# A change to a kernel

A Trainium2 kernel in raw Bass. Each change is traced through the code before it is run; then its result is given, and at the end why.

## The inputs

From the reference program:

~~~python
kernel_name = 'mk_sandwich_d2_jaxref_r4_3179f4'
~~~

The reference program's inputs, by name, type and shape:

~~~text
L0_attn_x: float32 [2, 1024, 1024]
L0_attn_Win: float32 [128, 1024]
L0_attn_bin: float32 [128]
L0_attn_ln1_w: float32 [4, 128]
L0_attn_ln1_b: float32 [4, 128]
L0_attn_phz_re: float32 [4, 128]
L0_attn_phz_im: float32 [4, 128]
L0_attn_lc_re: float32 [4, 128]
L0_attn_lc_im: float32 [4, 128]
L0_attn_sc_lin: float32 [4, 128]
L0_attn_ln2_w: float32 [4, 128]
L0_attn_ln2_b: float32 [4, 128]
L0_attn_W1: float32 [4, 512, 128]
L0_attn_b1: float32 [4, 512]
L0_attn_W2: float32 [4, 128, 512]
L0_attn_b2: float32 [4, 128]
L0_attn_lnl_w: float32 [128]
L0_attn_lnl_b: float32 [128]
L0_attn_Wout: float32 [1024, 128]
L0_attn_bout: float32 [1024]
L0_ffn_w1q: float32 [2752, 256]
L0_ffn_a1: float32 [2, 1024]
L0_ffn_b1: float32 [2752, 2]
L0_ffn_w3q: float32 [2752, 256]
L0_ffn_a3: float32 [2, 1024]
L0_ffn_b3: float32 [2752, 2]
L0_ffn_w2q: float32 [1024, 688]
L0_ffn_a2: float32 [2, 2752]
L0_ffn_b2: float32 [1024, 2]
L1_attn_Wq: float32 [1024, 1024]
L1_attn_Wkv: float32 [1024, 512]
L1_attn_Wo: float32 [1024, 1024]
L1_attn_bo: float32 [1024]
L1_ffn_W_org: float32 [1024, 1024]
L1_ffn_lora_down: float32 [8, 1024, 64]
L1_ffn_lora_up: float32 [8, 64, 1024]
L1_ffn_lora_keys: float32 [8, 128]
L1_ffn_Wq: float32 [128, 1024]
~~~

## The kernel

This version passes the check below. Parts that the changes do not touch are left out, as marked.

~~~python
from contextlib import ExitStack
import numpy as np
import concourse.bass as bass
from concourse import mybir
F32 = mybir.dt.float32
F32R = mybir.dt.float32r
ACT = mybir.ActivationFunctionType
ALU = mybir.AluOpType
AX = mybir.AxisListType.X
MUL, ADD, SUB = ALU.mult, ALU.add, ALU.subtract
NT = 16
D = 1024
EPS = 1e-5
FH = 2752
# ... lines 15 to 21 left out
class Sig:
    def __init__(self, k, name, by=1, of=None, n=0):
        self.s = of.s if of else k.ctx.enter_context(k.nc.semaphore("s_" + name))
        self.by, self.n = by, n + (of.n if of else 0)
    def __call__(self, n):
        return self.s, (self.n + n) * self.by
class Own:
    def __init__(self, sig):
        self.e, self.s, self.n = None, sig.s, 0
# ... lines 31 to 37 left out
    def wait(self, n=None):
        self.e.wait_ge(self.s, self.n if n is None else n)
class K:
    def __init__(self, nc, ctx, io, out):
        self.nc, self.ctx, self.io, self.out = nc, ctx, io, out
        self.PS = ctx.enter_context(nc.psum_tensor("PS", [128, 4096], F32))
        self.cst = ctx.enter_context(nc.sbuf_tensor("cst", [128, 128 + 128 + 128 + 8], F32))
        self.ident = self.cst[:, 0:128]
        self.cmat = self.cst[:, 128:256]
        self.ones = self.cst[:, 256:384]
        self.onediv = self.cst[:, 384:385]
        self.maskw = ctx.enter_context(nc.sbuf_tensor("maskw", [128, 512], F32))
        self.small = self.maskw[:, 0:384].rearrange("p (t n) -> p t n", t=8)
        self.mhalf = ctx.enter_context(nc.sbuf_tensor("mhalf", [128, 16], F32))
        self.cst_in = Sig(self, "cst_in", 16)
        self.mh = Sig(self, "mh")
        self.mine = {e: Own(Sig(self, "own_" + e)) for e in ("act", "dve")}
        self.bar = Sig(self, "bar")
        self.scr = [nc.dram_tensor(f"scr{i}", (NT * 128, D), F32, kind="Internal").ap() for i in range(7)]
        self.sum_d = nc.dram_tensor("sum_d", (128, 512), F32, kind="Internal").ap()
        self.rec_d = nc.dram_tensor("rec_d", (128, 512), F32, kind="Internal").ap()
        self.ctxT = nc.dram_tensor("ctxT", (D, NT * 128), F32, kind="Internal").ap()
        self.ldx = [Sig(self, f"ldx{i}", 16) for i in range(4)]
        self.stx = [Sig(self, f"stx{i}", 16) for i in range(4)]
        self.sty = [Sig(self, f"sty{i}", 16) for i in range(4)]
        (self.y_var, self.y_rs, self.y_nm, self.y_yn, self.x_add, self.x_var, self.x_rs, self.x_nm, self.x_xn) = self.sigs(
            "", "y_var y_rs y_nm y_yn x_add x_var x_rs x_nm x_xn")
        self.used = {"T": 0, "x": [0] * 4, "y": [0] * 4}
        self.extra = [0] * 4
    def sigs(self, pre, names):
        return [Sig(self, pre + n) for n in names.split()]
# ... lines 69 to 78 stand in the diff
        self.x_src, self.x_dst, self.xn_dst = x_src, x_dst, xn_dst
        self.nx, self.ny, self.per = len(xs), ny or len(ys), per
        self.T = k.used["T"]
        self.x0, self.y0, self.extra = list(k.used["x"]), list(k.used["y"]), list(k.extra)
        k.used["T"] += NT
        for t in range(NT):
            k.used["x"][t % self.nx] += 1
            if xn_dst is not None:
                k.used["y"][t % self.ny] += 1
    def places(self, t):
        return self.x0[t % self.nx] + t // self.nx + 1
    def loaded(self, t):
        return self.k.ldx[t % self.nx](self.places(t) + self.extra[t % self.nx])
    def stores(self, t):
        return self.y0[t % self.ny] + t // self.ny + 1
    def small(self, t, at=0):
        return self.k.small[:, (self.T + t) % 8, 24 * at:24 * at + 24]
    def sp_load(self, e, t):
        k, i = self.k, t % self.nx
        if t >= self.nx:
            e.wait_ge(*k.stx[i](self.places(t) - 1))
            if self.xn_dst is not None:
                e.wait_ge(*k.x_xn(self.xn(t - self.nx)))
        e.dma_start(self.xs[i], self.x_src[128 * t:128 * t + 128, :]).then_inc(k.ldx[i].s, 16)
    def xn(self, t):
        return self.T + t + 1
# ... lines 105 to 108 left out
    def sp_store_xn(self, e, t):
        k, i = self.k, t % self.ny
        e.wait_ge(*k.x_xn(self.xn(t)))
# ... lines 112 to 133 left out
    def add(self, e, t):
        k, i = self.k, t % self.nx
        e.wait_ge(*k.y_yn(self.T + t + 1))
        e.wait_ge(*self.loaded(t))
        e.tensor_tensor(self.xs[i], self.xs[i], self.ys[t % len(self.ys)], ADD).then_inc(k.x_add.s, 1)
    def dve_x(self, e, own, t):
        e.wait_ge(*self.k.x_add(self.T + t + 1))
        self.stats(e, own, self.xs[t % self.nx], self.small(t, 1), self.k.x_var)
    def dve_x_nm(self, e, t):
        k, s = self.k, self.small(t, 1)
        e.wait_ge(*k.x_rs(self.T + t + 1))
# ... lines 145 to 150 left out
    def pool_x(self, e, t):
        k, s = self.k, self.small(t, 1)
        e.wait_ge(*k.x_var(self.T + t + 1))
        e.tensor_tensor(s[:, 15:16], s[:, 14:15], k.mhalf[:, 0:1], ALU.pow).then_inc(k.x_rs.s, 1)
    def act_y(self, e, t, y):
# ... lines 156 to 162 left out
        e.activation(self.ys[t % len(self.ys)], y, ACT.Identity, scale=s[:, 15:16], bias=s[:, 16:17]).then_inc(k.y_yn.s, 1)
    def act_x(self, e, t):
        k, s = self.k, self.small(t, 1)
        e.wait_ge(*k.x_nm(self.T + t + 1))
        e.activation(self.ys[t % len(self.ys)], self.xs[t % self.nx], ACT.Identity, scale=s[:, 15:16],
                     bias=s[:, 16:17]).then_inc(k.x_xn.s, 1)
# ... lines 169 to 177 left out
class StageA:
    def __init__(self, k, x_src, x_dst, xn_dst):
        self.k, self.x_src = k, x_src
        nc = k.nc
        with ExitStack() as ctx:
            def sb(name, shape, dt=F32):
                return ctx.enter_context(nc.sbuf_tensor("a_" + name, shape, dt))
# ... lines 185 to 205 left out
        self.ldx = k.ldx
# ... lines 207 to 215 left out
        self.then = None
        self.cos_at, self.conv_at = {}, {}
        self.plan()
        self.tail = Tail(k, [x[:, :] for x in self.xin], self.ys, x_src, x_dst, xn_dst, ny=2, per=4)
# ... lines 220 to 235 left out
    def plan(self):
# ... lines 237 to 250 left out
        for t in range(NT):
# ... lines 252 to 257 left out
            before = t - (2 if t < 8 else 1)
# ... lines 259 to 271 left out
        before = "phase", 1
        for level in range(7):
            add("dve", (2.1, 2.1, 2.1, 2.1, 2.4, 2.8, 3.5)[level], ("tabs", level), before)
            before = "tabs", level
        for level, l in ((7, 0), (7, 2), (8, 0), (8, 2), (9, 0), (9, 1), (9, 2), (9, 3)):
            add("act", {7: 1.6, 8: 2.0, 9: 1.4}[level], ("tabu", level, l), before)
            before = "tab", level, l
# ... lines 279 to 306 left out
        for t in range(NT):
            q, before = t // 4, self.out_before(t)
# ... lines 309 to 359 left out
        for key, (_, _, after) in steps.items():
# ... lines 361 to 391 left out
    def sp(self, e):
        k, io, T = self.k, self.k.io, self.tail
        e.dma_start(self.xin[0][:, :], self.x_src[0:128, :]).then_inc(self.ldx[0].s, 16)
# ... lines 395 to 397 left out
        e.dma_start(self.xin[1][:, :], self.x_src[128:256, :]).then_inc(self.ldx[1].s, 16)
        e.dma_start(self.win_in, io["winT"].rearrange("(c p) n -> p c n", p=128)).then_inc(self.ldw["win"].s, 16)
        for t in range(2, NT):
            if t >= 4:
                e.wait_ge(*self.tr(t - 3))
            e.dma_start(self.xin[t % 4][:, :], self.x_src[128 * t:128 * t + 128, :]).then_inc(self.ldx[t % 4].s, 16)
# ... lines 404 to 437 left out
    def pe_tr(self, e, t):
        k = self.k
        e.wait_ge(*self.xn(t + 1))
# ... lines 441 to 462 left out
    def pe_out(self, e, t):
        k, T, q, c, before = self.k, self.tail, t // 4, 128 * (t % 4), self.out_before(t)
# ... lines 465 to 469 left out
        if before is not None:
            e.wait_ge(*k.y_yn(T.T + before + 1))
# ... lines 472 to 489 left out
    def pe_step(self, e, name, q, i):
        k, W, nth = self.k, self.W[q], self.nth
# ... lines 492 to 530 left out
        k, T = self.k, self.tail
# ... lines 532 to 555 left out
    def act_xn(self, e, t):
        s, x = self.k.small[:, t % 8, :], self.xin[t % 4]
        e.wait_ge(*self.nm(t + 1))
        e.activation(x[:, :], x[:, :], ACT.Identity, scale=s[:, 15:16], bias=s[:, 16:17]).then_inc(self.xn.s, 1)
# ... lines 560 to 583 left out
    def act_step(self, e, own, name, q, i):
        k, W, nth = self.k, self.W[q], self.nth
        B0 = 2 * q
        if name == "keep":
            e.wait_ge(*self.center(nth["center", q, i]))
            e.activation(W["sq"][:, :], k.bank(B0), ACT.Square).then_inc(self.keep.s, 1)
        elif name == "kept":
            e.wait_ge(*self.center(nth["center", q, i]))
            e.copy(W["cs"][:, :], k.bank(B0)).then_inc(self.kept.s, 1)
        elif name == "affine":
# ... lines 594 to 598 left out
            e.activation(W["y"][:, :], W["cs"][:, :], f, scale=w, bias=b).then_inc(self.affine.s, 1)
# ... lines 600 to 603 left out
    def dve(self, e):
        k, T = self.k, self.tail
# ... lines 606 to 609 left out
        for name, *at in self.order["dve"]:
            if name[:2] == "b_":
                self.then.first_dve(e, name, *at)
            elif name == "stats":
                e.wait_ge(*self.ldx[at[0] % 4](at[0] // 4 + 1))
# ... lines 615 to 687 left out
        T = [tmp[:, 512 * i:512 * i + 4 * n].rearrange("p (l n) -> p l n", l=4) for i in range(4)]
        c, s = self.cosT[:, :, 0:n], self.sinT[:, :, 0:n]
        cb = cn.rearrange("p (l o) -> p l o", o=1).broadcast_to([128, 4, n])
        sb = sn.rearrange("p (l o) -> p l o", o=1).broadcast_to([128, 4, n])
# ... lines 692 to 731 left out
    def dve_step(self, e, own, name, q, i):
        k, W, nth = self.k, self.W[q], self.nth
# ... lines 734 to 739 left out
        elif name == "scale":
            e.wait_ge(*self.spread(nth["spread", q, i]))
            e.wait_ge(*self.kept(nth["kept", q, i]))
            e.tensor_tensor(W["cs"][:, :], W["cs"][:, :], k.bank(B0 + 1), MUL).then_inc(self.scale.s, 1)
# ... lines 744 to 747 left out
        elif name == "scans":
# ... lines 749 to 758 left out
            e.tensor_tensor_scan(W["SA"][:, :], rb, W["a1"][:, :], n1, MUL, ADD).then_inc(self.scans.s, 1)
            e.tensor_tensor_scan(W["SB"][:, :], rb, W["cs"][:, :], n2, MUL, ADD).then_inc(self.scans.s, 1)
# ... lines 761 to 774 left out
    def pool(self, e):
        k, T = self.k, self.tail
        e.wait_ge(*k.mh(1))
        for name, *at in self.order["pool"]:
# ... lines 779 to 791 left out
            elif name == "inputq":
                q, i = at
                W, ts = self.W[q], slice(512 * (q % 2), 512 * (q % 2) + 512)
                e.wait_ge(*self.affine(self.nth["affine", q, 2 * i]))
                e.wait_ge(*self.tab(self.tabs[9, i] if q % 2 else 11))
                e.tensor_tensor(W["cs"][:, :], W["y"][:, :], self.sinT[:, i, ts], MUL).then_inc(self.inputq.s, 1)
            elif name == "convq":
                q, i = at
                W, ts = self.W[q], slice(512 * (q % 2), 512 * (q % 2) + 512)
                e.wait_ge(*self.scans(2 * self.nth["scans", q, i]))
                e.tensor_tensor(W["cs"][:, :], W["SB"][:, :], self.sinT[:, i, ts], MUL).then_inc(self.convq.s, 1)
# ... lines 803 to 808 left out
MS = [115] * 5 + [113]
NS = [4 * m for m in MS]
C0 = [4 * 115 * c for c in range(6)]
# ... lines 812 to 817 stand in the diff
                return ctx.enter_context(nc.sbuf_tensor("b_" + name, shape, dt))
            with nc.sbuf_tensor("b_w13", [128, 4 * FH], F32) as w13:
                self.w13 = w13
            self.w13l, self.w13h = sb("w13l", [128, 4 * FH], F32R), sb("w13h", [128, 4 * FH], F32R)
            self.bx = sb("bx", [96, FH], F32R)
            self.a13, self.sel = sb("a13", [128, 8, 32]), sb("sel", [128, 2, 96])
            self.xnb = sb("xn", [128, 1024])
            self.xT = sb("xT", [128, 8, 128])
            self.a2 = sb("a2", [128, 2 * FH])
            self.xs = sb("xs", [128, 2, 128])
            self.xsh, self.xsl = sb("xsh", [128, 2, 2, 128], F32R), sb("xsl", [128, 2, 2, 128], F32R)
            self.usb = sb("usb", [128, 128])
            self.ux, self.ur = sb("ux", [96, 2, 2, 128], F32R), sb("ur", [96, 2, 128], F32R)
            self.g = [sb(f"g{i}", [128, 460]) for i in range(3)]
            self.prod = [sb("pr0", [128, 460])]
            with nc.sbuf_tensor("b_bx_in", [96, FH], F32) as bx_in:
                self.bx_in = bx_in
            self.prod.append(sb("pr1", [128, 460]))
            self.u2 = sb("u2", [128, 2, 6])
            self.gf, self.g2 = sb("gf", [128, 6, 115]), sb("gp", [128, 230])
            self.gfh, self.gfl = sb("gfh", [128, 6, 128], F32R), sb("gfl", [128, 6, 128], F32R)
            with nc.sbuf_tensor("b_w2", [128, 6, 1024], F32) as w2:
                self.w2 = w2
            self.w2l, self.w2h = sb("w2l", [128, 6, 1024], F32R), sb("w2h", [128, 6, 1024], F32R)
            self.xr = [sb(f"x{i}", [128, 1024]) for i in range(2)]
            self.yr = [sb(f"y{i}", [128, 1024]) for i in range(2)]
        self.ldc, self.ldb, self.lda, self.ld2 = (Sig(k, "b_ld" + n, 16) for n in "cba2")
        self.ldn, self.ldw = Sig(k, "b_ldn", 16), Sig(k, "b_ldw", 16)
        (self.whi_s, self.wlop_s, self.wlod_s, self.bhi_s, self.blo_s, self.w2hi_s, self.w2lo_s, self.tr_s, self.xt_s, self.fold_s, self.usb_s, self.xsum_s, self.xhi_s, self.xlo_s,
         self.low_s, self.lowc_s, self.lowd_s, self.up_s, self.silu_s, self.gate_s, self.gf_s, self.u2_s, self.u2r_s,
         self.gtr_s, self.ghi_s, self.glo_s, self.down_s) = k.sigs(
            "b_", "whi wlop wlod bhi blo w2hi w2lo tr xt fold usb xsum xhi xlo low lowc lowd up silu gate gf u2 u2r gtr ghi glo down")
        self.tail = Tail(k, [x[:, :] for x in self.xr], [y[:, :] for y in self.yr], x_src, x_dst, xn_dst)
    def chunk(self, w, c):
        return w[:, 4 * C0[c]:4 * C0[c] + 4 * NS[c]].rearrange("p (v c n) -> p v c n", v=2, c=2)
    def sp_w13(self, e):
        for c in range(6):
            cols = slice(4 * C0[c], 4 * C0[c] + 4 * NS[c])
            e.dma_start(self.w13[:, cols], self.k.io["w13"][:, cols]).then_inc(self.ldc.s, 16)
    def sp_first(self, e):
        io = self.k.io
        self.sp_xn(e, 0)
        e.dma_start(self.bx_in[:, :], io["bx"]).then_inc(self.ldb.s, 16)
        e.dma_start(self.a13[:, :, :], io["a13T"].rearrange("(c p) n -> p c n", p=128)).then_inc(self.ldw.s, 16)
        e.dma_start(self.sel[:, :, :], io["sel"]).then_inc(self.ldw.s, 16)
    def sp_a2(self, e):
        e.dma_start(self.a2[:, :], self.k.io["a2"].partition_broadcast(128)).then_inc(self.lda.s, 16)
    def sp_w2(self, e):
        e.dma_start(self.w2[0:115, :, :], self.k.io["w2x"].rearrange("(c p) n -> p c n", p=115)).then_inc(self.ld2.s, 16)
    def sp_xn(self, e, t):
        if t > 0:
            e.wait_ge(*self.tr_s(2 * t))
        e.dma_start(self.xnb[:, :], self.xn_src[128 * t:128 * t + 128, :]).then_inc(self.ldn.s, 16)
    def sp(self, e):
        T = self.tail
        for t in range(NT):
# ... lines 874 to 880 stand in the diff
        k, o = self.k, self.k.bank(5)
        if hf == 0:
            e.wait_ge(*self.ldn(t + 1))
            if t > 0:
                e.wait_ge(*self.lowd_s(t))
            else:
                first = self.first.tail
                e.wait_ge(*k.y_yn(first.T + 13))
# ... lines 889 to 910 left out
    def pe_up(self, e, t, c):
# ... lines 912 to 914 left out
        if t == 0:
# ... lines 916 to 918 left out
            if c < 2:
                e.wait_ge(*k.y_yn(self.first.tail.T + 14 + c))
        if p >= 2:
            e.wait_ge(*self.gate_s(p - 1))
# ... lines 923 to 934 left out
        m.then_inc(self.up_s.s, 1)
    def pe_gtr(self, e, t, i):
# ... lines 937 to 946 left out
        m.then_inc(self.gtr_s.s, 1)
    def pe_down(self, e, t, s):
        if s == 0:
# ... lines 950 to 952 left out
            e.wait_ge(*self.k.y_yn(self.tail.T + t))
# ... lines 954 to 989 left out
    def act_whi(self, e, c):
        cols = slice(4 * C0[c], 4 * C0[c] + 4 * NS[c])
        e.wait_ge(*self.ldc(6))
        e.copy(self.w13h[:, cols], self.w13[:, cols]).then_inc(self.whi_s.s, 1)
    def act_bhi(self, e, i):
        cols = slice(920 * i, min(920 * i + 920, FH))
        e.wait_ge(*self.ldb(1))
        e.copy(self.bx[:, cols], self.bx_in[:, cols]).then_inc(self.bhi_s.s, 1)
    def act_w2hi(self, e, i):
        e.wait_ge(*self.ld2(1))
# ... lines 1000 to 1015 left out
    def act_xhi(self, e, t):
        e.wait_ge(*self.xsum_s(3 * t + 3))
        if t >= 2:
            e.wait_ge(*self.up_s(6 * (t - 1)))
        e.copy(self.xsh[:, t % 2, :, :], self.xs[:, :, :]).then_inc(self.xhi_s.s, 1)
    def act_low(self, e, t):
# ... lines 1022 to 1024 left out
        if t >= 2:
            e.wait_ge(*self.up_s(6 * (t - 1)))
# ... lines 1027 to 1029 left out
    def act_silu(self, e, t, c):
        p = 6 * t + c
        e.wait_ge(*self.up_s(p + 1))
        if p >= 3:
            e.wait_ge(*self.u2_s(2 * p - 4))
            e.wait_ge(*self.gf_s(2 * p - 5))
        e.activation(self.g[p % 3][:, 0:NS[c]], self.k.bank(2 * (p % 2))[:, 0:NS[c]], ACT.Silu).then_inc(self.silu_s.s, 1)
    def act_ghi(self, e, t, i):
        e.wait_ge(*self.gtr_s(2 * t + i + 1))
# ... lines 1039 to 1058 left out
    def act(self, e):
        T, y = self.tail, self.k.bank(6, 2)
        for t in range(1, NT):
            for c in range(6):
# ... lines 1063 to 1076 left out
                if t > 1 and c == 4:
                    T.act_x(e, t - 2)
                if t == 1 and c == 5:
                    first = self.first.tail
                    for u in (14, 15):
                        e.wait_ge(*self.k.sty[u % 2](first.stores(u)))
                if c == 5:
                    T.act_y(e, t - 1, y)
# ... lines 1085 to 1091 stand in the diff
        a = 4 * C0[c] + 2 * NS[c] * half
        cols = slice(a, a + 2 * NS[c])
        e.wait_ge(*self.whi_s(c + 1))
# ... lines 1095 to 1112 left out
    def dve_gate(self, e, t, c):
# ... lines 1114 to 1116 left out
        e.tensor_tensor(g, g, up, MUL).then_inc(self.gate_s.s, 1)
    def dve_acc(self, e, t, c):
        p, n = 6 * t + c, NS[c]
        g = self.g[p % 3][:, 0:n]
        e.wait_ge(*self.gate_s(p + 1))
        if t == 0 and c == 0:
            e.wait_ge(*self.lda(1))
        if c == 0 and t > 0:
            e.wait_ge(*self.u2r_s(t))
        for r in range(2):
            a = 2 * C0[c] + n * r
            if p > 0:
                e.wait_ge(*self.u2_s(2 * p - 1 + r))
            e.scalar_tensor_tensor(out=self.prod[r][:, 0:n], in0=g, scalar=0.5, in1=self.a2[:, a:a + n], op0=MUL, op1=MUL,
                                   accum_out=self.u2[:, r, c:c + 1]).then_inc(self.u2_s.s, 1)
    def dve_u2(self, e, t):
        e.wait_ge(*self.u2_s(12 * t + 12))
        if t > 0:
            e.wait_ge(*self.gtr_s(2 * t))
# ... lines 1136 to 1157 left out
    def dve(self, e):
        T, y = self.tail, self.k.bank(6, 2)
        own = self.k.mine["dve"].on(e)
        for t in range(1, NT):
            for c in range(6):
# ... lines 1163 to 1175 left out
                if t > 1 and c == 3:
                    T.dve_x(e, own, t - 2)
# ... lines 1178 to 1184 left out
                    self.dve_u2(e, t)
        for i in range(2):
            self.dve_glo(e, 15, i)
# ... lines 1188 to 1198 stand in the diff
        xs = self.xs[:, :, :]
        e.wait_ge(*self.xt_s(2 * t + 2))
        if t > 0:
# ... lines 1202 to 1206 left out
    def pool_gf(self, e, t, c):
        p, m = 6 * t + c, MS[c]
        g = self.g[p % 3]
        e.wait_ge(*self.gate_s(p + 1))
# ... lines 1211 to 1215 left out
        if t > 0 and c in (0, 4):
            e.wait_ge(*self.gtr_s(2 * t - 1 + c // 4))
# ... lines 1218 to 1226 left out
    def pool(self, e):
        T = self.tail
# ... lines 1229 to 1259 left out
WO = [642, 676, 683, 690]
WO_DVE = [728, 730, 732, 734]
WO_IN = [S - 4 for S in WO] + [697, 698, 699, 700]
# ... lines 1263 to 1291 stand in the diff
        self.rs = k.cmat[:, 64:80]
        self.xin = [xin[0][:, :], xin[1][:, :], self.cH[:, :], self.cS[:, :]]
        self.x1h, self.x1m = self.Q4[:, 0:8, :], self.Q4[:, 8:12, :]
        self.raws = {1: self.V[:, 6:8, :, :, :].rearrange("p a b g d -> p (a b g d)").rearrange("p (c n) -> p c n", c=8)}
        self.wvh = [self.K4[:, 4 * q, :].rearrange("p (c n) -> p c n", c=4) for q in range(2)]
        self.wvl = [self.K4[:, 4 * q + 2, :].rearrange("p (c n) -> p c n", c=4) for q in range(2)]
        self.x1_d = nc.dram_tensor("x1_d", (2, 128, 8, 1024), F32, kind="Internal").ap()
        (self.given_s, self.xtr_s, self.xhi_s, self.xlo_s, self.vmm_s, self.vcp_s, self.qmm_s, self.qhi_s, self.qlo_s,
# ... lines 1300 to 1308 stand in the diff
        self.den, self.ctx = [Sig(k, f"c_den{i}", 16) for i in range(2)], [Sig(k, f"c_ctx{i}", 16) for i in range(2)]
        self.x1st, self.x1ld = Sig(k, "c_x1st", 16), [Sig(k, f"c_x1ld{i}", 16) for i in range(2)]
        self.dsum_s = Sig(k, "c_dsum", 1, self.psum_s, self.adds(14, 6))
        self.wod = [Sig(k, "c_wod", 16, s, n) for s, n in zip(self.x1ld + self.k4, (8, 8, 48, 48))]
        self.tables()
    def tables(self):
        self.step_at, self.evac_at, self.place_at, self.split_at = {}, {}, {}, {}
        for n, (what, slots, place) in enumerate(JOBS):
            if slots:
# ... lines 1318 to 1322 left out
                for q in range(4):
                    self.split_at.setdefault(slots[15] + 2 + q // (2 if soon else 1), []).append((n + 1, q))
# ... lines 1325 to 1332 left out
        for o, a in [(0, a) for a in range(48)] + [(0, 48)] + [(1, a) for a in range(LEAD)]:
            keeps.append(turn(o, a))
        for o in range(16):
            for s in range(48):
                A = 48 * o + s + 48 + LEAD
                if A < 768:
                    keeps.append(turn(A // 48, A % 48))
                if s == 38 and o < 15:
                    keeps.append(turn(o + 1, 48))
                if s == 5 and o > 0:
                    keeps.append(turn(o, 50))
                if s == 9:
                    kept = turn(o, 49)
                if s == 21:
                    keeps.append(kept)
# ... lines 1348 to 1356 stand in the diff
            return io["wv"][:, 128 * n:128 * n + 128]
        what = JOBS[n - 1][0]
        if n == 2 or what in ("K2", "K3"):
# ... lines 1360 to 1384 left out
    def sp_w(self, e, n):
        if n < len(JOBS) + 1:
            if n > 1:
                e.wait_ge(*self.wlo_s(1 if n == 2 else self.pieces(n - 1)))
            e.dma_start(self.raws.get(n, self.raw[:, :, :]), self.weight(n).rearrange("(c p) n -> p c n", p=128)).then_inc(self.wld[n % 2].s, 16)
    def sp_wo(self, e, c):
# ... lines 1391 to 1398 left out
        done = self.wld[n % 2] if c < 4 else self.wod[c - 4]
        e.dma_start(self.wo_raw[c], self.k.io["wo"][128 * c:128 * c + 128, :]).then_inc(done.s, 16)
    def sp_x(self, e, u):
# ... lines 1402 to 1408 stand in the diff
        if self.shared(n):
            self.place(e, n, part, range(2, 4))
# ... lines 1411 to 1413 left out
    def place(self, e, n, part, heads):
# ... lines 1415 to 1417 left out
        if what in ("K0", "K1", "K2", "K3"):
# ... lines 1419 to 1424 left out
            for g in heads:
                j, s = 2 * g + first, slice(32 * g, 32 * g + 32)
                for r, q in ((0, self.qh[s, part, :]), (32, self.qh[s, part, :]), (64, self.low(n, part)[s, :])):
                    e.dma_start(self.K4[r:r + 32, j, c].bitcast(F32), q.bitcast(F32)).then_inc(self.k4[part].s, 16)
# ... lines 1429 to 1435 left out
        for g in heads:
            q, s = 4 * (o % 3) + g, slice(32 * g, 32 * g + 32)
            for r, x in ((0, self.qh[s, part, :]), (32, self.low(n, part)[s, :]), (64, self.qh[s, part, :])):
                e.dma_start(self.Q4[r:r + 32, q, c].bitcast(F32), x.bitcast(F32)).then_inc(self.placed[part].s, 16)
    def sp_mrow(self, e, o):
# ... lines 1441 to 1444 left out
        e.dma_start(self.Q4[96:97, q:q + 4, :].bitcast(F32).rearrange("a q (t n) -> a (q t) n", n=128),
# ... lines 1446 to 1469 left out
                        ).then_inc(self.ctx[E % 2].s, 16)
    FINISH = (8, 12, 20, 24, 42), (8, 12, 16, 19, 36)
# ... lines 1472 to 1483 stand in the diff
            if u == 11:
                self.sp_w(e, 3)
        self.sp_w(e, 4)
# ... lines 1487 to 1489 left out
        self.sp_w(e, 5)
        for n in (2, 3):
            for part in range(2):
                self.sp_place(e, n, part)
            self.sp_w(e, n + 4)
# ... lines 1495 to 1497 left out
        for o in range(16):
            for s in range(48):
# ... lines 1500 to 1506 left out
                for n, q in self.split_at.get(S, ()):
                    if q == 3:
                        self.sp_w(e, n + 2)
# ... lines 1510 to 1513 left out
                if S == 722:
                    self.then.sp_first(e)
        self.sp_finish(e, 30, 4)
        self.then.sp_second(e)
        for step in range(5):
            self.sp_finish(e, 31, step)
        for i in range(2):
# ... lines 1521 to 1527 stand in the diff
            m = e.transpose(k.PS[:, 512 * bk + 128 * c:512 * bk + 128 * c + 128], self.xin[u % 4][:, 128 * c:128 * c + 128],
                            k.ident)
        m.then_inc(self.xtr_s.s, 1)
    def x_of(self, early, c, cols):
        if early:
            return self.x1h[:, c, cols], (self.x1m if c < 4 else self.x1l)[:, c % 4, cols]
        return self.xth[:, c, cols], self.xtl[:, c, cols]
# ... lines 1535 to 1549 left out
    def pe_job(self, e, n, q):
        what, slots, _ = JOBS[n]
        part, c = q // 8, q % 8
        if c == 0:
            if part == 0:
                e.wait_ge(*self.wlo_s(self.pieces(self.piece_of(n))))
            if what == 8:
                e.wait_ge(*self.x1ld[part](8))
            if slots:
# ... lines 1559 to 1564 stand in the diff
        o = self.k.bank(self.job_bank(n, part))
        h, l = self.x_of(what == "K0", c, cols)
        wh, wl = self.w(self.piece_of(n))
# ... lines 1568 to 1580 left out
    def pe_amax(self, e, o, a):
# ... lines 1582 to 1588 left out
        e.matmul(bank[:, 0:hi - lo], self.Q4[0:96, 4 * (o % 3) + g, 128 * t:128 * t + 128],
                 self.K4[0:96, HEADS[o % 8], lo:hi], start=True, stop=True).then_inc(self.amax_s.s, 1)
# ... lines 1591 to 1595 left out
    def pe_score(self, e, o, r, g):
# ... lines 1597 to 1604 left out
        e.matmul(self.k.bank(i % 3)[:, 0:hi - lo], self.K4[0:97, HEADS[o % 8], 128 * kt:128 * kt + 128],
                 self.Q4[0:97, 4 * (o % 3) + g, lo:hi], start=True, stop=True).then_inc(self.score_s.s, 1)
    def pe_pv(self, e, o, r):
# ... lines 1608 to 1615 left out
        P = self.P[:, (12 * o + r) % 3, :, :]
# ... lines 1617 to 1676 left out
    def act_w(self, e, n):
        if n < len(JOBS) + 1:
            e.wait_ge(*self.wld[n % 2](n // 2 + 1))
            if n < 2:
                raw = self.raws.get(n, self.raw[:, :, :])
                for q in range(2):
                    m = e.copy(self.wvh[q][:, :, 128 * n:128 * n + 128], raw[:, 4 * q:4 * q + 4, :])
                m.then_inc(self.whi_s.s, 1)
                return
            if n >= 4:
                e.wait_ge(*self.qmm_s(2 * n - 4 if n < 7 else 2 * n - 2))
            e.copy(self.w(n)[0][:, :, :], self.raw[:, :, :]).then_inc(self.whi_s.s, 1)
    def act_w4(self, e, n, q):
        if n < len(JOBS) + 1:
            e.wait_ge(*self.wld[n % 2](n // 2 + 1))
            e.wait_ge(*self.qmm_s(2 * n - 2))
            e.copy(self.wh[:, 2 * q:2 * q + 2, :], self.raw[:, 2 * q:2 * q + 2, :]).then_inc(self.whi_s.s, 1)
    def act_wo(self, e, c, q):
# ... lines 1695 to 1697 left out
        e.copy(self.xth[:, c, cols], self.raw[:, :, :].rearrange("p c n -> p (c n)")[:, cols]).then_inc(self.whi_s.s, 1)
    def act_x(self, e, u):
        cols = slice(128 * (u % 8), 128 * (u % 8) + 128)
        e.wait_ge(*self.xtr_s(u + 1))
        e.copy((self.x1h if u < 8 else self.xth)[:, :, cols], self.k.bank(2 * (u % 2), 2).rearrange("p (c n) -> p c n", c=8)
               ).then_inc(self.xhi_s.s, 1)
# ... lines 1704 to 1730 left out
    def act_exp(self, e, o, r, g):
# ... lines 1732 to 1744 left out
        e.activation(self.P[:, R % 3, g, 0:hi - lo], self.k.bank(i % 3)[:, 0:hi - lo], ACT.Exp, scale=SCALE).then_inc(self.exp_s.s, 1)
    def act_evac(self, e, E, sums):
# ... lines 1747 to 1756 left out
        e.wait_ge(*self.pv_s(12 * (E // 2) + (4, 12)[E % 2]))
        if E >= 2:
            e.wait_ge(*self.ctx[E % 2](E // 2))
# ... lines 1760 to 1770 stand in the diff
                self.act_v(e, u - 3)
            if u in (12, 13):
                self.act_job(e, 0, u - 12)
# ... lines 1774 to 1778 left out
        for n in range(1, 5):
# ... lines 1780 to 1784 left out
            if n < 4:
                self.act_w(e, n + 3)
# ... lines 1787 to 1812 left out
    def dve_w(self, e, n):
        if n < len(JOBS) + 1:
            e.wait_ge(*self.whi_s(n + 1))
            if n < 2:
                c = slice(128 * n, 128 * n + 128)
                raw = self.raws.get(n, self.raw[:, :, :])
                for q in range(2):
                    m = e.tensor_tensor(self.wvl[q][:, :, c], raw[:, 4 * q:4 * q + 4, :], self.wvh[q][:, :, c].bitcast(F32), SUB)
                m.then_inc(self.wlo_s.s, 1)
                return
            wh, wl = self.w(n)
            e.tensor_tensor(wl[:, :, :], self.raw[:, :, :], wh[:, :, :].bitcast(F32), SUB).then_inc(self.wlo_s.s, 1)
    def dve_w4(self, e, n, q):
        if n < len(JOBS) + 1:
            cs = slice(2 * q, 2 * q + 2)
            e.wait_ge(*self.whi_s(self.pieces(n - 1) + q + 1))
            e.tensor_tensor(self.wl[:, cs, :], self.raw[:, cs, :], self.wh[:, cs, :].bitcast(F32), SUB).then_inc(self.wlo_s.s, 1)
    def dve_wo(self, e, c, q):
        cols = slice(256 * q, 256 * q + 256)
        e.wait_ge(*self.whi_s(self.pieces(len(JOBS) + c) + q + 1))
        e.tensor_tensor(self.xtl[:, c, cols], self.raw[:, :, :].rearrange("p c n -> p (c n)")[:, cols],
                        self.xth[:, c, cols].bitcast(F32), SUB).then_inc(self.wlo_s.s, 1)
# ... lines 1835 to 1853 left out
    def dve_wo8(self, e, c):
        i, raw = c - 4, self.wo_raw[c]
        e.wait_ge(*self.wod[i](1))
        e.wait_ge(*self.qmm_s(2 * len(JOBS)))
        e.tensor_copy(self.xth[:, c, :], raw).then_inc(self.wo_s.s, 1)
        e.wait_ge(*self.wo_s(2 * i + 1))
        e.tensor_tensor(self.xtl[:, c, :], raw, self.xth[:, c, :].bitcast(F32), SUB).then_inc(self.wo_s.s, 1)
    def dve_x(self, e, u):
        cols = slice(128 * (u % 8), 128 * (u % 8) + 128)
        src = self.k.bank(2 * (u % 2), 2).rearrange("p (c n) -> p c n", c=8)
        e.wait_ge(*self.xhi_s(u + 1))
        if u < 8:
            e.tensor_tensor(self.x1m[:, :, cols], src[:, 0:4, :], self.x1h[:, 0:4, cols].bitcast(F32), SUB)
            e.tensor_tensor(self.x1l[:, :, cols], src[:, 4:8, :], self.x1h[:, 4:8, cols].bitcast(F32), SUB).then_inc(self.xlo_s.s, 1)
        else:
            e.tensor_tensor(self.xtl[:, :, cols], src, self.xth[:, :, cols].bitcast(F32), SUB).then_inc(self.xlo_s.s, 1)
    def dve_job(self, e, n, part):
        e.wait_ge(*self.qhi_s(2 * n + part + 1))
        before = [(0, 0)] if (n, part) == (0, 1) else [(0, 1)] if (n, part) == (1, 0) else \
            [(n - 1, part)] if 2 <= n < 5 or (n, part) == (5, 0) else [(n - 1 + part, 1 - part)] if n >= 5 else []
        for m in before:
# ... lines 1875 to 1891 left out
    def dve_rec(self, e, E):
        e.wait_ge(*self.den[E % 2](7 * (E // 2) + 2))
        e.reciprocal(self.rs[:, :], self.rs[:, :]).then_inc(self.rec_s.s, 1)
# ... lines 1895 to 1904 stand in the diff
            if u in (12, 13):
                self.dve_job(e, 0, u - 12)
        for n in (1, 2):
            for part in range(2):
                self.dve_job(e, n, part)
            self.dve_w(e, n + 3)
        ahead = [(0, a) for a in range(48)] + [(1, a) for a in range(LEAD)]
        for q in range(32):
# ... lines 1913 to 1916 left out
            if q == 24:
                self.dve_w(e, 6)
        for o in range(16):
            for s in range(48):
# ... lines 1921 to 1941 left out
                if S == 738:
                    self.then.first_dve(e)
# ... lines 1944 to 1946 left out
    def pool_mul(self, e, E):
        c = slice(512 * (E % 2), 512 * (E % 2) + 512)
        e.wait_ge(*self.den[E % 2](7 * (E // 2) + 7))
# ... lines 1950 to 1955 stand in the diff
        for o in range(16):
            for r, (kt, lo, hi) in enumerate(ROUNDS):
                P, n = self.P[:, (12 * o + r) % 3, :, :], hi - lo
                if r == 6 and (o, r) not in LAST:
                    e.wait_ge(*self.pair_s(4 * o + 4))
                    e.wait_ge(*self.exp_s(48 * o + 4 * r + 2))
                    e.tensor_tensor(S[:, 0:2, :], S[:, 0:2, :], P[:, 0:2, :], ADD)
                    e.wait_ge(*self.exp_s(48 * o + 4 * r + 4))
                    e.tensor_tensor(S[:, 2:4, :], S[:, 2:4, :], P[:, 2:4, :], ADD).then_inc(self.psum_s.s, 1)
# ... lines 1965 to 1967 left out
                if lo == 128 * kt:
                    e.affine_select(out=P[:, :, 0:128], in_=P[:, :, 0:128], compare_op=ALU.is_ge, fill=0.0, base=0,
# ... lines 1970 to 1977 left out
                for gs in [slice(g, g + 1) for g in range(4)] if (o, r) in BY_HEAD else [slice(0, 4)]:
                    m = e.tensor_tensor(S[:, gs, 512 - n:512], S[:, gs, 512 - n:512], P[:, gs, 0:n], ADD)
# ... lines 1980 to 1985 left out
class StageD:
    def __init__(self, k, first, before, x_src, x_mid, xn_mid, x_dst):
        self.k, self.before, self.xn_mid, self.x_mid = k, before, xn_mid, x_mid
        nc = k.nc
# ... lines 1990 to 1998 stand in the diff
            self.xh, self.xl = sb("xh", [128, 8, 128], F32R), sb("xl", [128, 8, 128], F32R)
            self.bo, self.one = sb("bo", [128, 1024], F32R), sb("one", [128, 128], F32R)
            self.org = sb("org", [128, 1024])
# ... lines 2002 to 2010 stand in the diff
            "d_", "bias whi wlo xhi xlo out sums acc")
        self.cd, self.cp, self.ca, self.ups, self.eff, self.sum, self.tr = (
            Sig(k, "d", 1, s, NT) for s in (first.var, first.rs, first.nm, first.xn, first.tr, first.xh, first.xl))
        xs, ys = [x[:, :] for x in self.xr], [y[:, :] for y in self.yr]
        self.T = Tail(k, xs, ys, x_src, x_mid, xn_mid), Tail(k, xs, ys, x_mid, x_dst, None)
    def tail(self, u):
# ... lines 2017 to 2027 left out
        T, t = self.T[0], u - NT
        e.wait_ge(*k.sty[t % 3](T.stores(t)))
        e.dma_start(self.inr[u % 2][:, :], self.xn_mid[src:src + 128, :]).then_inc(self.ldi[u % 2].s, 16)
    def sp_x(self, e, u):
        k, (T, t) = self.k, self.tail(u)
        if NT <= u < NT + 3:
            first, last = self.T[0], NT - 3 + (t - 1) % 3
            e.wait_ge(*k.stx[t](first.places(last)))
            e.wait_ge(*k.x_xn(first.xn(last)))
        if u >= NT:
            first = self.T[0]
            e.wait_ge(*k.stx[t % 3](first.places(t)))
        T.sp_load(e, t)
# ... lines 2041 to 2044 left out
    def sp_first(self, e):
        C = self.before
        e.wait_ge(*C.score_s(720))
        e.wait_ge(*C.amax_s(720))
        for i in range(2):
            e.wait_ge(*C.ctx[i](8))
        self.sp_in(e, 0)
        e.dma_start(self.org[0:64, :], self.k.io["bo"].partition_broadcast(64)).then_inc(self.ldb.s, 16)
        self.sp_in(e, 1)
        self.sp_x(e, 0)
# ... lines 2055 to 2098 left out
    def pe_out(self, e, u, half):
        k, (T, t) = self.k, self.tail(u)
# ... lines 2101 to 2104 left out
        if half == 0 and u >= 2:
            T2, t2 = self.tail(u - 2)
            e.wait_ge(*k.y_yn(T2.T + t2 + 1))
        if half == 1 and u == 0:
            e.wait_ge(*self.bias(1))
        if half == 0 and u == 0:
            e.wait_ge(*self.before.wlo_s(self.before.pieces(len(JOBS) + 4)))
            e.wait_ge(*self.before.wo_s(8))
        if half == 0 and u == 1:
            e.wait_ge(*self.before.evs_s(32))
            e.wait_ge(*self.before.evv_s(32))
# ... lines 2116 to 2187 left out
        k, (T, t) = self.k, self.tail(u)
# ... lines 2189 to 2198 left out
    def act_chunk(self, e, c):
        e.wait_ge(*self.sum(c + 1))
        e.copy(self.W[c // 8][0][:, c % 8, :], self.org[:, :]).then_inc(self.whi.s, 1)
# ... lines 2202 to 2271 left out
    def dve(self, e):
        k = self.k
        own = k.mine["dve"].on(e)
        for u in range(2 * NT + 1):
# ... lines 2276 to 2296 left out
            if 0 < u <= NT:
                T.dve_x(e, own, t)
                T.dve_x_nm(e, t)
    def pool(self, e):
        k = self.k
        for u in range(2 * NT):
            T, t = self.tail(u)
            T.pool_y(e, t)
            if u == 0:
                self.before.pool_mul(e, 31)
            if u < NT:
                T.pool_x(e, t)
                e.wait_ge(*k.x_xn(T.xn(t)))
# ... lines 2310 to 2319 left out
def program(nc, io, out):
    with ExitStack() as ctx:
        k = K(nc, ctx, io, out)
        x, s = io["x"], k.scr
# ... lines 2324 to 2330 stand in the diff
            @block.sync
            def _(e):
                for n, stage in enumerate(stages):
                    stage.sp(e)
                    k.barrier(e, n)
            @block.tensor
            def _(e):
                for n, stage in enumerate(stages):
                    stage.pe(e)
                    k.barrier(e, n)
            @block.scalar
            def _(e):
                for n, stage in enumerate(stages):
                    stage.act(e)
                    k.barrier(e, n)
            @block.vector
            def _(e):
                for n, stage in enumerate(stages):
                    stage.dve(e)
                    k.barrier(e, n)
            @block.gpsimd
            def _(e):
                for n, stage in enumerate(stages):
                    stage.pool(e)
# ... lines 2355 to 2409 left out
def kernel(**inputs):
# ... lines 2411 to 2414 left out
    io = {n: nc.dram_tensor("in_" + n, a.shape, mybir.dt.from_np(a.dtype), kind="ExternalInput").ap()
# ... lines 2416 to 2420 left out
~~~

## The check

Each version is built for the chip and then run in the instruction-level simulator with its race detector on. The run must end, and the outputs must be finite and agree with the reference within bounds. A version can fail by a data race, a semaphore race, a deadlock, NaN or inf, wrong values, a read of memory that it has not written, or a refusal by the build. The simulator fills memory that was never written with NaN and refuses most reads of bytes that still belong to an earlier tile.

## Change 1, to the kernel above

~~~diff
--- before.py
+++ after.py
@@ -69,10 +69,10 @@
     def bank(self, b, n=1):
         return self.PS[:, 512 * b:512 * (b + n)]
     def barrier(self, e, stage):
-        if stage in (0, 2):
+        if stage < 3:
             return
         e.drain().then_inc(self.bar.s, 1)
-        e.wait_ge(*self.bar(5 * (stage + 1) // 2))
+        e.wait_ge(*self.bar(5))
 class Tail:
     def __init__(self, k, xs, ys, x_src, x_dst, xn_dst, ny=None, per=NT):
         self.k, self.xs, self.ys = k, xs, ys
@@ -812,6 +812,7 @@
 class StageB:
     def __init__(self, k, first, x_src, xn_src, x_dst, xn_dst):
         self.k, self.first, self.xn_src = k, first, xn_src
+        self.then = None
         nc = k.nc
         with ExitStack() as ctx:
             def sb(name, shape, dt=F32):
@@ -874,7 +875,11 @@
             T.sp_load(e, t)
             if t + 3 < NT:
                 self.sp_xn(e, t + 3)
+            if t == 14:
+                self.then.sp_first(e, 0)
             T.sp_store_x(e, t)
+            if t == 14:
+                self.then.sp_first(e, 1)
             T.sp_store_xn(e, t)
         T.sp_end(e)
     def pe_trans(self, e, t, hf):
@@ -1085,7 +1090,11 @@
         for i in range(2):
             self.act_ghi(e, 15, i)
         T.act_x(e, 14)
+        for n in range(2):
+            self.then.act_w(e, n)
+        self.then.act_x(e, 0)
         T.act_y(e, 15, y)
+        self.then.act_x(e, 1)
         T.act_x(e, 15)
     def wlo(self, e, i):
         c, half = i // 2, i % 2
@@ -1188,11 +1197,15 @@
         T.add(e, 14)
         T.dve_x(e, own, 14)
         T.dve_x_nm(e, 14)
+        for n in range(2):
+            self.then.dve_w(e, n)
         e.wait_ge(*self.down_s(32))
         T.dve_y(e, own, 15, y)
         T.dve_y_nm(e, 15)
+        self.then.dve_x(e, 0)
         T.add(e, 15)
         T.dve_x(e, own, 15)
+        self.then.dve_x(e, 1)
         T.dve_x_nm(e, 15)
     def pool_xsum(self, e, t):
         v = self.xT[:, :, :].rearrange("p (j c) n -> p j c n", c=2)
@@ -1263,29 +1276,31 @@
 LAST = [(14, r) for r in range(7, 12)] + [(15, r) for r in range(6, 12)]
 BY_HEAD = {(4, r) for r in range(8, 12)} | {(8, r) for r in range(9, 12)}
 class StageC:
-    def __init__(self, k, xn_src):
-        self.k, self.xn_src = k, xn_src
+    def __init__(self, k, before, xn_src):
+        self.k, self.before, self.xn_src = k, before, xn_src
         nc = k.nc
         with ExitStack() as ctx:
             def sb(name, shape, dt=F32):
                 return ctx.enter_context(nc.sbuf_tensor("c_" + name, shape, dt))
-            self.xth, self.xtl = sb("xth", [128, 8, 1024], F32R), sb("xtl", [128, 8, 1024], F32R)
-            self.K4, self.Q4 = sb("K4", [128, 8, 1024], F32R), sb("Q4", [128, 12, 1024], F32R)
+            self.Q4, self.K4 = sb("Q4", [128, 12, 1024], F32R), sb("K4", [128, 8, 1024], F32R)
+            with ExitStack() as early:
+                self.x1l = early.enter_context(nc.sbuf_tensor("c_x1l", [128, 4, 1024], F32R))
+                xin = [early.enter_context(nc.sbuf_tensor(f"c_xin{i}", [128, 1024], F32)) for i in range(2)]
+            self.P = sb("P", [128, 3, 4, 512])
+            self.raw = sb("raw", [128, 8, 128])
             self.V = sb("V", [128, 8, 2, 8, 32])
             with ExitStack() as late:
                 wo7, _, wo5, wo6 = (late.enter_context(nc.sbuf_tensor(f"c_wo{c}", [128, n], F32))
                                     for c, n in ((7, 1024), (4, 512), (5, 1024), (6, 1024)))
+            self.wo_raw = [self.raw[:, :, :].rearrange("p c n -> p (c n)")] * 5 + [wo5[:, :], wo6[:, :], wo7[:, :]]
             self.qh, self.ql = sb("qh", [128, 2, 512], F32R), sb("ql", [128, 512], F32R)
             self.wh, self.wl = sb("wh", [128, 8, 128], F32R), sb("wl", [128, 8, 128], F32R)
             self.mT = [sb(f"mT{i}", [32, 128], F32R) for i in range(2)]
             self.cH, self.cS = sb("cH", [128, 1024]), sb("cS", [128, 1024])
-            self.raw = sb("raw", [128, 8, 128])
-            self.wo_raw = [self.raw[:, :, :].rearrange("p c n -> p (c n)")] * 5 + [wo5[:, :], wo6[:, :], wo7[:, :]]
             with ExitStack() as early:
-                self.x1l = early.enter_context(nc.sbuf_tensor("c_x1l", [128, 4, 1024], F32R))
-                xin = [early.enter_context(nc.sbuf_tensor(f"c_xin{i}", [128, 1024], F32)) for i in range(2)]
                 self.wh2, self.wl2 = (early.enter_context(nc.sbuf_tensor(f"c_w{i}2", [128, 8, 128], F32R)) for i in "hl")
-            self.P, self.S = sb("P", [128, 3, 4, 512]), sb("S", [128, 4, 512])
+            self.S = sb("S", [128, 4, 512])
+            self.xth, self.xtl = sb("xth", [128, 8, 1024], F32R), sb("xtl", [128, 8, 1024], F32R)
         self.then = None
         self.maskw = k.maskw
         self.mc = k.cmat[:, 0:64].rearrange("p (i g t) -> p i g t", i=2, g=4)
@@ -1300,9 +1315,7 @@
          self.whi_s, self.wlo_s, self.amax_s, self.mx_s, self.mtr_s, self.mtc_s, self.score_s, self.exp_s, self.diag_s,
          self.pair_s, self.psum_s, self.pv_s, self.sum_s, self.evv_s, self.evs_s, self.rec_s, self.mul_s, self.wo_s) = k.sigs(
             "c_", "given xtr xhi xlo vmm vcp qmm qhi qlo whi wlo amax mx mtr mtc score exp diag pair psum pv sum evv evs rec mul wo")
-        self.x0 = [k.used["x"][i] + k.extra[i] for i in range(4)]
-        for i in range(4):
-            k.extra[i] += 4
+        self.xld = [Sig(k, "c_x", 16, s, n) for s, n in ((before.ldc, 6), (before.ldb, 1), (before.lda, 1), (before.ld2, 1))]
         self.wld = [Sig(k, f"c_wld{i}", 16) for i in range(2)]
         self.placed, self.k4 = ([Sig(k, f"c_{n}{part}", 16) for part in range(2)] for n in ("placed", "k4"))
         self.mrow = [Sig(k, f"c_mrow{i}", 16) for i in range(2)]
@@ -1348,9 +1361,6 @@
         turn(16, 50)
     def turn_bank(self, o, a):
         return self.k.bank(self.bank_of[o, a])
-    def ldx(self, i, n):
-        s = self.k.ldx[i]
-        return s(self.x0[i] + n)
     def weight(self, n):
         io = self.k.io
         if n < 2:
@@ -1402,7 +1412,7 @@
         t = (u + 8) % 16
         if u >= 4:
             e.wait_ge(*self.xtr_s(u - 3))
-        e.dma_start(self.xin[u % 4], self.xn_src[128 * t:128 * t + 128, :]).then_inc(self.k.ldx[u % 4].s, 16)
+        e.dma_start(self.xin[u % 4], self.xn_src[128 * t:128 * t + 128, :]).then_inc(self.xld[u % 4].s, 16)
     def sp_place(self, e, n, part):
         self.place(e, n, part, range(2) if self.shared(n) else range(4))
     def act_place(self, e, n, part):
@@ -1472,12 +1482,20 @@
     def finish_at(self, S, step):
         first, second = ((S - f[step]) // 48 if (S - f[step]) % 48 == at else -1 for f, at in zip(self.FINISH, (16, 0)))
         return 2 * first if first >= 0 else 2 * second - 1 if second > 0 else None
+    def sp_first(self, e, i):
+        B = self.before
+        if i == 0:
+            e.wait_ge(*B.up_s(96))
+            self.sp_x(e, 0)
+            e.wait_ge(*B.u2_s(192))
+            self.sp_w(e, 0)
+            self.sp_w(e, 1)
+            self.sp_x(e, 1)
+        else:
+            e.wait_ge(*B.gtr_s(32))
+            self.sp_x(e, 2)
+            self.sp_x(e, 3)
     def sp(self, e):
-        self.sp_x(e, 0)
-        self.sp_w(e, 0)
-        self.sp_w(e, 1)
-        for u in range(1, 4):
-            self.sp_x(e, u)
         self.sp_w(e, 2)
         for u in range(4, 16):
             self.sp_x(e, u)
@@ -1521,7 +1539,9 @@
             e.wait_ge(*self.ctx[i](16))
     def pe_x(self, e, u):
         k, bk = self.k, 2 * (u % 2)
-        e.wait_ge(*self.ldx(u % 4, u // 4 + 1))
+        e.wait_ge(*self.xld[u % 4](u // 4 + 1))
+        if u == 0:
+            e.wait_ge(*self.before.gate_s(96))
         if u >= 2:
             e.wait_ge(*self.xlo_s(u - 1))
         for c in range(8):
@@ -1559,6 +1579,8 @@
                 e.wait_ge(*self.qlo_s(2 * n + part))
             elif n > 0:
                 e.wait_ge(*self.qlo_s(2 * n + part - 1))
+            if n == 0:
+                e.wait_ge(*self.k.y_yn(self.before.tail.T + 16))
             if n == 1 and part == 0:
                 e.wait_ge(*self.vcp_s(16))
         cols = slice(512 * part, 512 * part + 512)
@@ -1760,11 +1782,8 @@
         e.copy(self.cH[:, c], self.k.bank(5)).then_inc(self.evv_s.s, 1)
     def act(self, e):
         for u in range(19):
-            if u < 16:
+            if 1 < u < 16:
                 self.act_x(e, u)
-            if u == 0:
-                self.act_w(e, 0)
-                self.act_w(e, 1)
             if u in (6, 12):
                 self.act_w(e, 2 if u == 6 else 3)
             if u >= 3:
@@ -1895,10 +1914,10 @@
     def dve(self, e):
         k = self.k
         for u in range(16):
-            self.dve_x(e, u)
-            if u == 0:
-                self.dve_w(e, 0)
-                self.dve_w(e, 1)
+            if u > 1:
+                self.dve_x(e, u)
+            if u == 4:
+                e.wait_ge(*k.x_xn(self.before.tail.xn(15)))
                 e.memset(self.maskw[:, 0:384], 0.0)
             if u in (6, 12):
                 self.dve_w(e, 2 if u == 6 else 3)
@@ -1950,6 +1969,7 @@
         e.tensor_tensor(self.cH[:, c], self.cH[:, c], self.cS[:, c], MUL).then_inc(self.mul_s.s, 1)
     def pool(self, e):
         S, adds = self.S, 0
+        e.wait_ge(*self.k.x_rs(self.before.tail.xn(15)))
         e.memset(self.K4[96:97, 1:8:2, :].bitcast(F32), -1.0).then_inc(self.given_s.s, 1)
         e.wait_ge(*self.vmm_s(16))
         e.memset(self.K4[96:97, 0:8:2, :].bitcast(F32), -1.0).then_inc(self.given_s.s, 1)
@@ -1990,9 +2010,6 @@
         with ExitStack() as ctx:
             def sb(name, shape, dt=F32):
                 return ctx.enter_context(nc.sbuf_tensor("d_" + name, shape, dt))
-            sb("wh1", [128, 8, 1024], F32R), sb("wl1", [128, 8, 1024], F32R)
-            self.wo = before.xth, before.xtl
-            wh0 = sb("wh0", [128, 8, 1024], F32R)
             self.acc, self.wqT = sb("acc", [128, 1024]), sb("wqT", [128, 8, 128])
             x1, x2 = sb("x1", [128, 1024]), sb("x2", [128, 1024])
             self.inr = [sb(f"in{i}", [128, 1024]) for i in range(2)]
@@ -2002,9 +2019,13 @@
             self.xr = [sb("x0", [128, 1024]), x1, x2]
             self.keyT, self.sm = sb("keyT", [128, 8]), sb("sm", [128, 2, 64])
             y0 = sb("y0", [128, 1024])
-            self.W = [(wh0, sb("wl0", [128, 8, 1024], F32R)), self.wo]
+            w0 = sb("wh0", [128, 8, 1024], F32R), sb("wl0", [128, 8, 1024], F32R)
             self.dn, self.up = sb("dn", [128, 4, 1024]), sb("up", [128, 4, 1024])
             self.yr = [y0] + [sb(f"y{i}", [128, 1024]) for i in (1, 2)]
+            sb("pad", [128, 504])
+            sb("wh1", [128, 8, 1024], F32R), sb("wl1", [128, 8, 1024], F32R)
+            self.wo = before.xth, before.xtl
+            self.W = [w0, self.wo]
         self.ldi = [Sig(k, f"d_ldi{i}", 16) for i in range(2)]
         self.ldb, self.ldd, self.ldo, self.ldu = (Sig(k, "d_ld" + n, 16) for n in "bdou")
         self.bias, self.whi, self.wlo, self.xhi, self.xlo, self.out, self.sums, self.acc_s = k.sigs(
@@ -2324,7 +2345,8 @@
         stages = [StageA(k, x, s[0], s[1])]
         stages.append(StageB(k, stages[0], s[0], s[1], s[2], s[3]))
         stages[0].then = stages[1]
-        stages.append(StageC(k, s[3]))
+        stages.append(StageC(k, stages[1], s[3]))
+        stages[1].then = stages[2]
         stages.append(StageD(k, stages[0], stages[2], s[2], s[4], s[5], out))
         stages[2].then = stages[3]
         with nc.Block() as block:
~~~

### Trace

1. Hunks in order.
- `barrier`: only stage 3 still drains, with `bar(5)`.
- StageB: gains `then`. SP calls `sp_first(e, 0)` and `sp_first(e, 1)` at t == 14. ACT gains C's `act_w(0..1)`, `act_x(0)`, `act_x(1)`. DVE gains `dve_w(0..1)`, `dve_x(0)`, `dve_x(1)`.
- StageC: takes `before`; SBUF order becomes Q4, K4, (x1l, xin), P, raw, V and so on, with xth/xtl last. `xld` reuses `ldc`, `ldb`, `lda`, `ld2`; `x0` and the `extra` bump go. `pe_x`, `pe_job`, DVE u == 4 and Pool gain waits.
- StageD: weights reordered, `pad` added, wh1/wl1 placed last.
- `program`: passes the stages along.

2. Barrier count. Five engines each increment `bar` once, at stage 3, and `bar(5)` matches. The stage 1 barrier is gone, so every B-to-C reuse of memory now needs its own order.

3. Bytes per partition from the stage base. B: w13l 0, w13h 44032, bx 88064, a13 99072, sel 100096, xnb 100864, xT 104960, a2 109056, xs 131072, xsh 132096, g0 139776, pr0 145296, pr1 147136, u2 148976, gf 149024, gfh 152704, gfl 155776, w2l 158848, w2h 183424, xr 208000, yr 216192, end 224384. C: Q4 0, K4 49152, P 81920 (x1l at 81920, xin at 98304 and 102400), raw 106496, V 110592, qh 126976, ql 131072, wh 133120, wl 137216, mT 141312, cH 142336, cS 146432, S 150528, xth 158720, xtl 191488, end 224256. C ends below B, so space is no issue; row padding adds about a hundred bytes to B only.

4. D: acc 0, wqT 4096, x1 8192, x2 12288, inr 16384, xh/xl 24576, bo 32768, one 36864, org 37376, x0 41472, keyT 45568, sm 45600, y0 46112, wh0 50208, wl0 82976, dn 115744, up 132128, y1 148512, y2 152608, pad 156704 plus 2016 = 158720. So wh1 and wl1 land exactly on xth and xtl, which `self.wo` uses.

5. Is `sp_first(e, 0)` early for its targets? `up_s(96)` means all 16*6 up groups ended. xin0 (98304 to 102400) covers bx, a13, sel and xnb, all consumed by or before those matmuls. raw (106496) covers xT and a2, and V[6:8] (122880 to 126976) covers a2; `u2_s(192)` = 16*6*2 closes the a2 reads. xin1 covers xnb and xT only. Closed.

6. `sp_first(e, 1)`: cH and cS (142336 to 150528) cover g1, g2, pr0, pr1, u2 and the head of gf. `gtr_s(32)` is the last gate transpose, which consumes gf; the product writes ended with `u2_s(192)`. Pool's read of g and DVE's read of u2 feed gf; the waits inside `pe_gtr` are left out, but the transpose needs those values. Closed on that basis.

7. DRAM source. u = 0..3 read tiles 8..11 of s[3]. Are those stores complete? `act_y` rewrites a two-slot ys, so it must wait on `sty`; those lines are left out, but the explicit `self.k.sty[u % 2](first.stores(u))` for the first tile shows the pattern. `act_y(13)` at t = 14 follows store 11, `act_y(12)` follows store 10, and both precede the silus that the last up depends on. Tiles 12..15 are read after `T.sp_end(e)`, which already had to complete stores, because a drain of engines does not finish these SP DMAs.

8. Semaphore reuse. `ldc` had six loads, the other three one each; offsets 6, 1, 1, 1 match. Old waits, such as `ldc(6)` = 96, are long met before `up_s(96)`, so new increments cannot satisfy one early. The Trainium skill warns about two DMAs in flight on one semaphore: u = 4 on the same one waits `xtr_s(1)`, after u = 0 was consumed. C no longer touches `k.ldx`, so dropping `extra` keeps D's counts right.

9. Deadlock? SP at t = 14 has issued `sp_load(14)`, so DVE `add(14)` can run and `sp_store_x(14)` proceeds. `sp_store_xn(14)` needs `act_x(14)`, placed before the new ACT work. ACT `then.act_x(0)` needs PE after `pe_down(15)`, which of the `y_yn` counts needs that of tile 14 only. DVE `dve_x(0)` needs that ACT copy, then `add(15)` needs `act_y(15)`, next on ACT. `dve_x(1)` needs `act_x(1)`, after `act_y(15)`. `act_x(15)` then needs `dve_x_nm(15)`. No cycle.

10. PSUM. `pe_x(0)` and `pe_x(1)` write banks 0-1 and 2-3; `gate_s(96)` covers the gate's reads, and silu precedes the gate. Banks 6-7 hold y for tile 15; `pe_job` n == 0 waits `y_yn(T + 16)`. The V matmuls' bank is in left-out lines; `pe_x(3)` already needs `xlo_s(2)`, hence `act_x(1)` after `act_y(15)`, but an earlier V group is not shown.

11. Later C writes. wvh/wvl in K4 and x1h/x1m in Q4 lie over w13l/w13h, free after the ups. Pool's K4 memset waits `x_rs` of tile 15, which follows `down_s(32)`. xth (u >= 8) follows the downs in PE order. xtl covers xr and yr: DVE waits `x_xn` at u == 4, and u = 8 loads follow `sp_end`. The maskw memset has the same `x_xn` guard, so `small` is free.

12. C to D, whose waits are unchanged. Q4 and acc..y0 keep their relative position: inr lies in Q4 slots 4 and 5 (o = 13), org and x0 in 9 to 11 (o = 14), closed by `score_s(720)` and `amax_s(720)`. wl0 moves over P, raw and V; it already lay on V, so it already had to follow the last pv.

13. dn used to cover cH's last half, cS, raw and the head of P; now V from 115744 on, qh and the head of ql, free earlier. up used to cover part of P and now covers the rest of ql, wh, wl, mT, cH and cS columns 0 to 519. Its load is left out; C.sp ends with `ctx[i](16)`, which covers it if issued after. The hidden issue point of the up load stays the weakest spot.

14. No printed line shows a fault. The riskiest new access is the SP load into xin, raw and V while B still runs, closed by `up_s(96)`, `u2_s(192)` and `gtr_s(32)`. A pass is forecast, with residual risk of a race in D's relocated up or V's bank.

Verdict before the run: it passes the check (chance of passing: 75 in 100).

### Result

The version passed the check. It also gave the right result on a Trainium2 chip.

## Why change 1 passed

A near version failed with a data race:

~~~text
RaceCondition: Serialization hazard (Pool instruction with Q7 core 6 writing SBUF partitions 96-111 then Pool instruction with Q7 core 0 writing SBUF partitions 96-111): the earlier instruction is Pool instruction #419 and engine Pool is only synchronized with Pool instructions through #418 when the current instruction issues; two Q7 cores both reading, or both writing, the same 16 SBUF partitions at the same time can corrupt data and hang the Pool engine (seen on trn2 hardware). Make the Pool engine wait for the earlier instruction's completion before it issues the current one.
Earlier instruction:
[cut]
~~~

From that version to this one:

~~~diff
--- before.py
+++ after.py
@@ -1970,4 +1970,5 @@
     def pool(self, e):
         S, adds = self.S, 0
+        e.wait_ge(*self.k.x_rs(self.before.tail.xn(15)))
         e.memset(self.K4[96:97, 1:8:2, :].bitcast(F32), -1.0).then_inc(self.given_s.s, 1)
         e.wait_ge(*self.vmm_s(16))
~~~

The place that broke in the near version was Pool's own queue at the B-to-C seam. `barrier` used to drain every engine after stage 1; with `if stage < 3: return`, nothing general separates Pool's last StageB instruction from StageC's first memset.

`pool_x` for tile 15 writes `s[:, 15:16]` on all 128 partitions, so core 6 holds partitions 96-111. The memset of `K4[96:97, 1:8:2, :]` starts at partition 96, so its core 0 works on that group. The message states the rule: two Q7 cores writing the same 16 partitions need a wait on completion. The GPSIMD page of the Trainium skill adds that consecutive Pool instructions are no barrier between cores.

The guard is `e.wait_ge(*self.k.x_rs(self.before.tail.xn(15)))`. `xn(15)` is T + 16, the count that tile 15's `pool_x` posts on completion through `.then_inc(k.x_rs.s, 1)`.

The near version lacks only that line and fails on core 6, then core 0, with Pool synchronized through #418 but not #419. The instruction text is cut; #419 is likely tile 15's `pool_x`, and the later one likely this memset.

The trace in hindsight. The forecast was right. Step 11 quoted the deciding wait, but used it only for memory reuse: "Pool's K4 memset waits `x_rs` of tile 15, which follows `down_s(32)`". The danger between two Pool instructions on the same partitions, at different addresses, was not tested. Step 14 placed the greatest risk on the SP load instead.

The recounted offsets, semaphore values and Q4 slots agree.

Steps 6, 7, 10, 12 and 13 rested partly on left-out lines: the waits inside `pe_gtr`, the `sty` waits and `sp_end`, V's bank, the last pv order, and the point where `up` is loaded. The pass settles the doubts over V's bank and the relocated `up` for the simulator's detector; the chip run gave the right result.

To carry over. When a barrier between two stages is removed, check Pool against itself: if its last instruction before the seam and its first after it start at different partitions but share a group of 16, look for a wait on the earlier one's completion.
